# A change to a kernel

A Trainium2 kernel in raw Bass. Each change is traced through the code before it is run; then its result is given, and at the end why.

## The inputs

From the reference program:

~~~python
kernel_name = 'mk_macaron_d2_jaxref_r8_595ff7'
~~~

The reference program's inputs, by name, type and shape:

~~~text
L0_attn_x: float32 [4, 1024, 128]
L0_attn_Wq: float32 [128, 128]
L0_attn_Wk: float32 [128, 128]
L0_attn_Wv: float32 [128, 128]
L0_attn_Wo: float32 [128, 128]
L0_attn_norm_w: float32 [128]
L0_ffn_Wg: float32 [128, 8]
L0_ffn_W1: float32 [8, 128, 256]
L0_ffn_W2: float32 [8, 256, 128]
L1_attn_key_in: float32 [256, 4, 128]
L1_attn_value_in: float32 [256, 4, 128]
L1_attn_ln_g: float32 [128]
L1_attn_ln_b: float32 [128]
L1_attn_Wu: float32 [256, 128]
L1_attn_bu: float32 [256]
L1_attn_Wv: float32 [256, 128]
L1_attn_bv: float32 [256]
L1_attn_Wb: float32 [128, 128]
L1_attn_bb: float32 [128]
L1_attn_qqw: float32 [128]
L1_attn_qqb: float32 [128]
L1_attn_qkw: float32 [128]
L1_attn_qkb: float32 [128]
L1_attn_lqw: float32 [128]
L1_attn_lqb: float32 [128]
L1_attn_lkw: float32 [128]
L1_attn_lkb: float32 [128]
L1_attn_Wo: float32 [128, 256]
L1_attn_bo: float32 [128]
L1_attn_w_rel: float32 [127]
L1_ffn_Wr: float32 [8, 128]
L1_ffn_W1: float32 [8, 128, 512]
L1_ffn_b1: float32 [8, 512]
L1_ffn_W2: float32 [8, 512, 128]
L1_ffn_b2: float32 [8, 128]
~~~

## The kernel

This version passes the check below. Parts that the changes do not touch are left out, as marked.

~~~python
from contextlib import ExitStack
import concourse.bass as bass
from concourse import mybir
F32 = mybir.dt.float32
BF16 = mybir.dt.bfloat16
F16 = mybir.dt.float16
I32 = mybir.dt.int32
ALU = mybir.AluOpType
ACT = mybir.ActivationFunctionType
AX = mybir.AxisListType.X
ds = bass.ds
P = 128
E = 8
NMAX = 512
# ... lines 15 to 22 left out
def program(nc, d, out):
    B, L, D = d["x"].shape
    T = B * L
    NT = T // P
    NS = T // NMAX
    TPS = NMAX // P
# ... lines 29 to 35 left out
    with ctx:
# ... lines 37 to 40 left out
        def sems(stage, *names):
            return {n: sem(f"{stage}_{n}") for n in names}
        class Signals(dict):
            def at(self, name, count):
                return self[name], self.base[name] + count
        kinds = {}
        def layer_sems(kind, totals):
# ... lines 48 to 50 left out
            for n, total in totals.items():
                if n not in have:
                    have[n] = [sem(f"{kind}_{n}"), 0]
# ... lines 54 to 56 left out
        bank = [ctx.enter_context(nc.psum_tensor(f"bank{i}", [P, NMAX], F32)) for i in range(8)]
        x = sb("x", [P, NT, P])
        xn = sb("xn", [P, NT, P])
# ... lines 60 to 76 left out
        credit = sb("credit", [P, 32])
# ... lines 78 to 103 left out
        stats = sb("stats", [P, NT, 6])
        nwt = sb("nwt", [P, 16, NT])
# ... lines 106 to 134 left out
        token_no = {k: iotas[:, P * PART + NT * i:P * PART + NT * (i + 1)] for i, k in enumerate((2, 1))}
        slot_i = sb("slot_i", [P, 2, NT], I32)
# ... lines 137 to 139 left out
        token = sb("token", [P, NSLOT], I32)
        per_e = sb("per_e", [P, 6, E])
        per_ei = sb("per_ei", [P, 2, E], I32)
# ... lines 143 to 147 left out
        pair_e = sb("pair_e", [1, UNITS // BODY], I32)
# ... lines 149 to 184 left out
        for st, hi, lo, loads in ((st_w1_1, w1h1, w1l1, ("w1", 16 * 2)), (st_w2_1, w2h1, w2l1, ("w1b", 16 * E))):
            spec = "p a b -> p (a b)" if st is st_w1_1 else "p a b c -> p (a b c)"
            splits.append((st, hi[:].rearrange(spec), lo[:].rearrange(spec), loads))
        PIECES = E * F1 // SPLIT
        def split_high(act):
            for st, hi, lo, (q, v) in splits:
                act.wait_ge(ld[q], v)
                for i in range(PIECES):
                    o = slice(SPLIT * i, SPLIT * (i + 1))
                    nc.scalar.activation(hi[:, o], st[:, o], ACT.Copy).then_inc(pr["w1h"], 1)
            act.wait_ge(pr["w1l"], 2 * PIECES)
        def split_low(dve):
            for which, (st, hi, lo, loads) in enumerate(splits):
                for i in range(PIECES):
                    o = slice(SPLIT * i, SPLIT * (i + 1))
                    dve.wait_ge(pr["w1h"], PIECES * which + i + 1)
                    nc.vector.tensor_tensor(lo[:, o], st[:, o], hi[:, o], ALU.subtract).then_inc(pr["w1l"], 1)
        def rows_pool(pool):
# ... lines 203 to 206 left out
            def done(ins):
                nonlocal n
                n += 1
                ins.then_inc(pr["rows"], 1)
                pool.wait_ge(pr["rows"], n)
# ... lines 212 to 217 left out
            done(nc.gpsimd.tensor_tensor(f, f, a, ALU.subtract))
            done(nc.gpsimd.tensor_copy(b, f))
            done(nc.gpsimd.tensor_tensor(f, f, b, ALU.subtract))
# ... lines 221 to 227 left out
        S_NEG, S_VAL, S_T, S_Y, S_B, S_RS, S_NB = 3, 4, 6, 8, 10, 12, 14
        def newton(done, value, t, y, b, res):
            done(nc.vector.tensor_scalar(t.bitcast(I32), value.bitcast(I32), 1, None, ALU.logical_shift_right))
            done(nc.vector.tensor_scalar(y.bitcast(I32), t.bitcast(I32), -1.0, float(0x5F3759DF), ALU.mult, ALU.add))
            for i in range(NEWTON):
                done(nc.vector.tensor_tensor(t, y, y, ALU.mult))
                done(nc.vector.scalar_tensor_tensor(b, t, -0.5, value, ALU.mult, ALU.mult))
                done(nc.vector.scalar_tensor_tensor(res if i == NEWTON - 1 else y, b, 1.5, y, ALU.add, ALU.mult))
        NEWTON = 3
        RSQRT_STEPS = 2 + 3 * NEWTON
        def moments(dve, q, n, view, twice=False, last=None):
            def done(ins, wait=True):
                nonlocal n
                n += 1
                ins.then_inc(q, 1)
                if wait:
                    dve.wait_ge(q, n)
            def rows(i, k):
                return view(nwt[:, i:i + k, :]) if k > 1 else view(nwt[:, i:i + 1, :])
            one = lambda i: view(nwt[:, i:i + 1, :])
            st = lambda i: view(stats[:, :, i].unsqueeze(1))
            K = 2 if twice else 1
            done(nc.vector.tensor_tensor(one(0), st(1), st(4), ALU.add), False)
            done(nc.vector.tensor_tensor(one(1), st(1), st(4), ALU.subtract), False)
            done(nc.vector.tensor_tensor(one(2), st(2), st(5), ALU.add))
            done(nc.vector.tensor_scalar(one(S_NEG), one(0), -0.5, None, ALU.mult), False)
            done(nc.vector.scalar_tensor_tensor(one(S_T), one(1), 0.25, one(1), ALU.mult, ALU.mult), False)
            done(nc.vector.tensor_scalar(one(S_Y), one(2), 1.0 / P, 1e-5, ALU.mult, ALU.add))
            done(nc.vector.tensor_tensor(one(S_VAL), one(S_T), one(S_Y), ALU.add))
            if twice:
                done(nc.vector.tensor_scalar(one(S_VAL + 1), one(S_VAL), 1.0 + 1e-5, -1e-5, ALU.mult, ALU.add))
            newton(done, *(rows(i, K) for i in (S_VAL, S_T, S_Y, S_B, S_RS)))
            for k in range(K):
                done(nc.vector.tensor_tensor(one(S_NB + k), one(S_NEG), one(S_RS + k), ALU.mult), False)
            if twice:
                done(nc.vector.tensor_scalar(one(0), one(S_RS), 1.0, None, ALU.add), False)
            dve.wait_ge(q, n)
            return n
        MOMENTS = {1: 7 + RSQRT_STEPS + 1, 2: 8 + RSQRT_STEPS + 3}
        def tiles_view(a, b):
            return lambda ap: ap[:, :, a:b]
        def layernorm(src, dst, groups, source_ready=(), halves=False):
            s = layer_sems("ln", dict(stat=NT, chain=len(groups) * MOMENTS[1], scal=len(groups), norm=NT, turned=NS,
                                      copied=NS, high=NS * halves, low=NS * halves))
            at = [sum(groups[:g]) for g in range(len(groups) + 1)]
            s.update(src=src, dst=dst, groups=[(a, b) for a, b in zip(at, at[1:])], ready=source_ready, halves=halves)
            return s
# ... lines 275 to 294 stand in the diff
                if i >= 2:
                    pe.wait_ge(*s.at("copied", i - 1))
                for j in range(TPS):
                    last = nc.tensor.transpose(bank[i % 2][:, P * j:P * (j + 1)], s["dst"][:, TPS * i + j, :], ident)
                last.then_inc(s["turned"], 1)
                if i >= 2:
                    after(i - 2)
            after(NS - 2)
            return after(NS - 1)
        def ln_logits(pe, s, router):
            def logits(i):
                pe.wait_ge(*s.at("copied", i + 1))
                for t in range(TPS * i, TPS * (i + 1)):
                    last = nc.tensor.matmul(bank[6][:, E * t:E * t + E], xnT[:, P * t:P * t + P], router,
                                            start=True, stop=True)
                return last
            return logits
        def ln_scalar(act, s, after=None):
            def norms(i):
                for g, (a, b) in enumerate(s["groups"]):
                    if a <= TPS * i < b:
                        act.wait_ge(*s.at("scal", g + 1))
                for t in range(TPS * i, TPS * (i + 1)):
                    nc.scalar.activation(s["dst"][:, t, :], s["src"][:, t, :], ACT.Identity,
                                         bias=nwt[:, S_NB, t:t + 1], scale=nwt[:, S_RS, t:t + 1]).then_inc(s["norm"], 1)
            def evict(i):
                o = slice(NMAX * i, NMAX * (i + 1))
                if s["halves"]:
# ... lines 323 to 327 left out
                if after is not None and i >= 2:
                    after(i - 2)
            norms(0)
            for i in range(NS):
                if i + 1 < NS:
                    norms(i + 1)
                evict(i)
            if after is not None:
                after(NS - 2)
                after(NS - 1)
# ... lines 338 to 346 left out
        def over_e(a):
            return a.unsqueeze(2).to_broadcast([P, NT, E])
        def over_t(a):
            return a.unsqueeze(1).to_broadcast([P, NT, E])
        RINGS = dict(xT=2, act=2, low=2, down=4, y=2)
# ... lines 352 to 354 left out
        GROUP = NT // B
# ... lines 356 to 394 left out
        def moe(stage, ln, index, FC, w1, w2, wr, bias, top2, order, lg=None):
            K, n = (2 if top2 else 1), SLOT_TILES[2 if top2 else 1]
            s = layer_sems("moe", dict(logits=1, exp=1, ptT=2 - K, count=(2 - K) * (SEARCH + 1), thr=2 - K,
# ... lines 398 to 403 left out
            s["lg"] = bank[6][:, 0:256] if lg is None else lg
            s.update(ln=ln, FC=FC, w1=w1, w2=w2, wr=wr, bias=bias, top2=top2, index=index, order=order, K=K, tiles=n)
# ... lines 406 to 409 left out
            def take(words):
                nonlocal o
# ... lines 412 to 420 left out
        def moe_tensor(pe, s, weights=(), biases=False):
            FC, K, tiles = s["FC"], s["K"], s["tiles"]
            router = bank[6]
            if s["ln"] is not None:
# ... lines 425 to 427 left out
            if not s["top2"]:
# ... lines 429 to 432 left out
                for i in range(SEARCH):
                    pe.wait_ge(*s.at("route", ROUTE_SEARCH + SK * i + 2))
                    nc.tensor.matmul(bank[7][:, 256:259], same_expert, srch[:, 8:11], start=True, stop=True)\
                        .then_inc(s["count"], 1)
                end = ROUTE_SEARCH + SK * SEARCH
                pe.wait_ge(*s.at("route", end + 1))
                nc.tensor.matmul(bank[7][:, 256:257], same_expert, srch[:, 8:9], start=True, stop=True)\
                    .then_inc(s["count"], 1)
# ... lines 441 to 450 left out
            for q in range(2 * K):
                pe.wait_ge(*s.at("onehot", q + 1))
                for t in range(PART):
                    last = nc.tensor.matmul(bank[7][:, 0:tiles], lo_hot[q % 2][:, :, t], hi_tok[q % 2][:, 0:tiles, t],
# ... lines 455 to 504 left out
            def down(t, k, e, js=(0, 1)):
# ... lines 506 to 509 left out
                pe.wait_ge(*s.at("low", t + 1 + RING))
# ... lines 511 to 552 left out
        def moe_scalar(act, s, meanwhile=None):
            FC = s["FC"]
# ... lines 555 to 557 left out
            if meanwhile is not None:
                meanwhile(act)
            act.wait_ge(*s.at("placed", 3))
            def waits(t):
                act.wait_ge(*s.at("up", t + 1))
                act.wait_ge(*s.at("low", t + 1))
                act.wait_ge(*s.at("down", t + 1))
            def plain(t, k):
                waits(t)
                for i in range(FC // 2):
                    o = slice(NMAX * i, NMAX * (i + 1))
# ... lines 569 to 571 left out
            def biased(t, k, e):
                waits(t)
                for u in range(FC):
                    o = slice(W * u, W * u + W)
# ... lines 576 to 594 left out
        def moe_vector(dve, s, early=None):
            FC, chain, K, tiles = s["FC"], s["route"], s["K"], s["tiles"]
            n = 0
            def done(ins):
                nonlocal n
                n += 1
                ins.then_inc(chain, 1)
                dve.wait_ge(chain, n)
# ... lines 603 to 607 left out
            for q, v in [s.at("logits", 1)] if s["ln"] is not None else s["ready"]:
                dve.wait_ge(q, v)
            done(nc.vector.tensor_reduce(small[:, 0, :], lg, AX, ALU.max))
            done(nc.vector.tensor_tensor(v3(R_B), lg, over_e(small[:, 0, :]), ALU.subtract))
# ... lines 612 to 615 left out
            def first_largest(value, maximum, onehot, sc_a, sc_b):
                done(nc.vector.tensor_reduce(maximum, v3(value), AX, ALU.max))
                done(nc.vector.tensor_tensor(v3(sc_a), v3(value), over_e(maximum), ALU.is_equal))
# ... lines 619 to 621 left out
            def prefix_sums(ready):
# ... lines 623 to 627 left out
                done(nc.vector.tensor_tensor(rt[:, R_A, :], rt[:, R_INC, :], tot, ALU.subtract))
# ... lines 629 to 636 left out
            else:
                i32 = lambda a: a.bitcast(I32)
# ... lines 639 to 648 left out
                for i in range(SEARCH):
                    base = i * SK + ROUTE_SEARCH
                    nc.vector.tensor_tensor(i32(cand), i32(T_).to_broadcast([P, 3]), i32(bits), ALU.bitwise_or)\
                        .then_inc(chain, 1)
                    dve.wait_ge(chain, base + 1)
# ... lines 654 to 656 left out
                    last.then_inc(chain, 1)
                    nc.vector.tensor_scalar(i32(bits), i32(bits), 2, None, ALU.logical_shift_right).then_inc(chain, 1)
                    nc.vector.tensor_copy(kept[:, 3:4], T_)
                    dve.wait_ge(*s.at("count", i + 1))
                    nc.vector.scalar_tensor_tensor(kept[:, 0:3], bank[7][:, 256:259], CAP - 0.5, cand,
                                                   ALU.is_ge, ALU.mult).then_inc(chain, 1)
                    dve.wait_ge(chain, base + 4)
                    nc.vector.tensor_reduce(T_, kept, AX, ALU.max).then_inc(chain, 1)
                    dve.wait_ge(chain, base + 5)
                n += SK * SEARCH
                done(nc.vector.tensor_scalar(pjunk, pT, T_, None, ALU.is_gt, ALU.add, accum_out=cnt[:, 0:1]))
                dve.wait_ge(*s.at("count", SEARCH + 1))
                done(nc.vector.tensor_scalar(need, bank[7][:, 256:257], -1.0, float(CAP), ALU.mult, ALU.add))
# ... lines 670 to 681 left out
                done(nc.vector.scalar_tensor_tensor(rt[:, R_PM, :], rt[:, R_SEL, :], 1.0, rt[:, R_A, :],
                                                    ALU.subtract, ALU.add))
# ... lines 684 to 686 left out
                done(nc.vector.tensor_tensor(v3(R_C), v3(R_B), over_e(small[:, 3, :]), ALU.subtract))
# ... lines 688 to 696 left out
            done(nc.vector.tensor_scalar(per_ei[:, 0, :], total, float(ALIGN[K] - 1), None, ALU.add))
            done(nc.vector.tensor_scalar(per_ei[:, 1, :], per_ei[:, 0, :], bits_w, bits_w, ALU.logical_shift_right,
# ... lines 699 to 701 left out
            done(nc.vector.tensor_tensor(first, end, padded, ALU.subtract))
# ... lines 703 to 710 left out
            done(nc.vector.tensor_scalar(slot_hi[:, 0:K], slot_a[:, 0:K], ROUND, ROUND, ALU.add, ALU.subtract))
            done(nc.vector.scalar_tensor_tensor(slot_lo[:, 0:K], slot_hi[:, 0:K], -float(P), slot, ALU.mult, ALU.add))
            dve.wait_ge(ld["consts2"], 64)
            for q in range(2 * K):
                k, part = q // 2, slice(PART * (q % 2), PART * (q % 2) + PART)
                if q >= 2:
                    dve.wait_ge(*s.at("inv", q - 1))
                lo, hi = (a[:, k, part].unsqueeze(1) for a in (slot_lo, slot_hi))
                nc.vector.tensor_tensor(lo_hot[q % 2], iota, lo.to_broadcast([P, P, PART]), ALU.is_equal)
                done(nc.vector.tensor_tensor(hi_hot[:, 0:tiles], iota[:, 0:tiles], hi.to_broadcast([P, tiles, PART]),
                                             ALU.is_equal))
                done(nc.vector.tensor_tensor(hi_tok[q % 2][:, 0:tiles], hi_hot[:, 0:tiles],
                                             token_no[K][:, part].unsqueeze(1).to_broadcast([P, tiles, PART]), ALU.mult))
                nc.vector.memset(srch[:, 23:24], 0.0).then_inc(s["onehot"], 1)
            pairs = s["pairs"]
            done(nc.vector.tensor_tensor(tcmp, starts[:, 2 if K == 1 else 0].unsqueeze(2).to_broadcast([1, UNITS, E]),
                                         end[0:1].unsqueeze(1).to_broadcast([1, UNITS, E]), ALU.is_ge))
            done(nc.vector.tensor_reduce(tsum[:, 0], tcmp, AX, ALU.add))
            done(nc.vector.tensor_scalar(tsum[:, 1], tsum[:, 0], float(E - 1), None, ALU.min))
# ... lines 730 to 734 left out
            if K == 1:
                own, empty = rt[:, R_A, 0:tiles], rt[:, R_A, P:P + tiles]
                done(nc.vector.tensor_scalar(own, iota[:, 0:tiles, 0], float(P), row_of, ALU.mult, ALU.add))
                done(nc.vector.scalar_tensor_tensor(empty, bank[7][:, 0:tiles], 0.0, own, ALU.is_equal, ALU.mult))
                nc.vector.scalar_tensor_tensor(token[:, 0:tiles], bank[7][:, 0:tiles], T / 2, empty, ALU.add, ALU.add)\
                    .then_inc(s["idx"], 1)
            else:
                nc.vector.tensor_scalar(token[:, 0:tiles], bank[7][:, 0:tiles], T / 2, None, ALU.add).then_inc(s["idx"], 1)
# ... lines 743 to 747 left out
            def copy_turned(t, k):
# ... lines 749 to 751 left out
                if K == 1:
# ... lines 753 to 755 left out
                    nc.vector.tensor_tensor(xT[:, W:2 * W], ps, xT[:, 0:W], ALU.subtract).then_inc(s["xT"], 1)
# ... lines 757 to 759 left out
            def low(t, k):
                r = k % 2
                dve.wait_ge(*s.at("act", t + 1 + RING))
                nc.vector.tensor_tensor(s["hl16"][:, k % 4], s["h32"][:, r], s["hh"][:, k % 4], ALU.subtract)\
                    .then_inc(s["low"], 1)
            def finish(t, c, k):
                dve.wait_ge(*s.at("down", t + 1 + RINGS["down"]))
                turns = BODY // YRING * c + k // YRING
                if K == 1:
                    dve.wait_ge(scattered[k % YRING], SCATTERED[k % YRING][s["index"]] + 32 * turns)
                else:
                    dve.wait_ge(ystored[k % YRING], YSTORED[k % YRING][s["index"]] + 16 * turns)
                nc.vector.tensor_copy(ysb[:, k % YRING], bank[5 + k % 2][:, 0:W].rearrange("p (j n) -> p j n", j=2))\
                    .then_inc(s["y"], 1)
            if early is not None:
                early(dve)
            loops, rest = pairs // BODY, pairs % BODY
            copy_turned(0, 0)
            copy_turned(1, 1)
            low(0, 0)
            copy_turned(2, 2)
            with dve.Fori(0, loops) as c:
                for k in range(BODY):
                    t = BODY * c + k
                    copy_turned(t + 3, k + 3)
                    low(t + 1, k + 1)
                    finish(t, c, k)
            for k in range(rest):
                t = BODY * loops + k
                if k + 3 < rest:
                    copy_turned(t + 3, k + 3)
                if k + 1 < rest:
# ... lines 792 to 798 stand in the diff
                for i, t in enumerate(tiles):
                    at = QUAD * (K * quad + k) + i
                    if K == 1:
                        dve.wait_ge(loaded[quad // 2], 16 + 32 * (s["layer"] + 1))
                    else:
                        dve.wait_ge(brought[at % TOK], BROUGHT[s["index"]] + 16 * (at // TOK + 1))
                    if k:
                        dve.wait_ge(*s.at("half", QUAD * quad + i + 1))
# ... lines 807 to 828 stand in the diff
            for g in range(B):
                tiles = slice(GROUP * g, GROUP * (g + 1))
                sp.wait_ge(*ln.at("norm", GROUP * (g + 1)))
                sp.dma_start(rows[:, tiles], xn[:, tiles]).then_inc(filled, 16)
            sp.dma_start(rows[:, NT:], xn[:, 0:SLOT_TILES[1] - NT]).then_inc(filled, 16)
        def slots_sync(sp, s):
            sp.wait_ge(*s.at("sent", 16 * NT))
            for t in range(0, s["pairs"], 2):
                if t >= BODY:
                    sp.wait_ge(*s.at("turned", t - BODY + 2))
                n = tiles_of(1, t) + tiles_of(1, t + 1)
                sp.dma_start(s["xs"][:, 2 * (t % BODY):2 * (t % BODY) + n],
                             s["xdram"].rearrange("(t p) c -> p t c", p=P)[:, 2 * t:2 * t + n])                    .then_inc(fetched[t % BODY // 2], 16)
            for r in range(YRING):
                sp.wait_ge(scattered[r], SCATTERED[r][s["index"] + 1])
            for q in range(NT // QUAD):
                row = P * QUAD * q + (QUAD * q >= NT // 2)
                sp.dma_start(yhome[:, QUAD * q:QUAD * (q + 1)],
                             s["ydram"][row:row + P * QUAD].rearrange("(t p) n -> p t n", p=P)).then_inc(loaded[q // 2], 16)
        def moe_rows_sync(sp, s):
            for g in range(B):
                tiles = slice(GROUP * g, GROUP * (g + 1))
                rows = s["xdram"].rearrange("(t p) c -> p t c", p=P)[:, tiles]
                sp.wait_ge(*s.at("hl", 2 * g + 2))
                sp.dma_start(rows, xhl[:, tiles]).then_inc(s["xrow"], 16)
        def moe_sync(sp, s):
# ... lines 855 to 858 left out
        def moe_rows_pool(pool, s):
            for g in range(B):
                tiles = slice(GROUP * g, GROUP * (g + 1))
                pool.wait_ge(*s["ln"].at("norm", GROUP * (g + 1)))
                nc.gpsimd.tensor_copy(xhl[:, tiles, 0:P], xn[:, tiles]).then_inc(s["hl"], 1)
                pool.wait_ge(*s.at("hl", 2 * g + 1))
                nc.gpsimd.tensor_tensor(xhl[:, tiles, P:2 * P], xn[:, tiles], xhl[:, tiles, 0:P], ALU.subtract)\
                    .then_inc(s["hl"], 1)
        def moe_pool(pool, s, meanwhile=None):
            if s["ln"] is not None:
# ... lines 869 to 882 left out
            if meanwhile is not None:
# ... lines 884 to 886 left out
        def slots_pool(pool, s, meanwhile=None):
# ... lines 888 to 890 left out
            for t in range(NT):
                nc.gpsimd.indirect_dma_start(
                    out=s["xdram"], out_offset=bass.IndirectOffsetOnAxis(ap=slot_i[:, 0, t:t + 1], axis=0),
                    in_=xn[:, t, :], in_offset=None).then_inc(s["sent"], 16)
            if meanwhile is not None:
# ... lines 896 to 905 left out
        def moe_bring_all(pool, s):
            for quad in range(NT // QUAD):
                moe_bring(pool, s, quad)
        def moe_bring(pool, s, quad):
            K = s["K"]
            for k in range(K):
                for i, t in enumerate(s["order"][QUAD * quad:QUAD * (quad + 1)]):
                    at = QUAD * (K * quad + k) + i
                    if at >= TOK:
                        pool.wait_ge(*s.at("comb" if k == K - 1 else "half", QUAD * (quad - TOK // (QUAD * K)) + i + 1))
# ... lines 916 to 921 left out
        gl = sems("gla", "q", "qcopied", "f", "fused", "a", "products", "inverses", "chain", "update", "dve", "scaled",
# ... lines 923 to 930 left out
        for i, n in enumerate(("kt", "v", "am", "oT", "sq", "S", "tmp")):
# ... lines 932 to 935 left out
        gy = xn
        def gla_queries(pe, ln):
            def queries(i):
# ... lines 939 to 942 left out
                nc.tensor.matmul(bank[2 + i % 2][:], wqT[:], xnT[:, NMAX * i:NMAX * (i + 1)], start=True, stop=True)\
                    .then_inc(gl["q"], 1)
            return queries
        def gla_tensor(pe, ln):
            pe.wait_ge(*ln.at("high", NS))
            pe.wait_ge(*ln.at("low", NS))
            pe.wait_ge(pr["gla"], 4)
            A, KV, O, DS, Y, FB = (bank[0], bank[1]), (bank[2], bank[3]), bank[4], bank[5], bank[6], bank[7]
            pe.wait_ge(gl["qcopied"], NS + 2)
            def keys(half):
                pe.wait_ge(gl["fused"], half + 1)
                nc.tensor.matmul(FB[:], wkT[:], xnT[:, ds(NMAX * half, NMAX)], start=True, stop=True).then_inc(gl["f"], 1)
            def batch(b, last):
                def stage1(i):
                    n, k, c = CH * b + i, i // TPS, slice(P * (i % TPS), P * (i % TPS) + P)
                    tok = ds(2 * NMAX * b + P * i, P)
# ... lines 959 to 968 left out
                def stage2(i):
                    n = CH * b + i
                    tok = ds(2 * NMAX * b + P * i, P)
# ... lines 972 to 1001 left out
        def gla_queries_scalar(act):
            def queries(i):
                act.wait_ge(gl["q"], i + 1)
                nc.scalar.activation(ga["qT"][:, NMAX * i:NMAX * (i + 1)], bank[2 + i % 2][:], ACT.Silu)\
                    .then_inc(gl["qcopied"], 1)
            return queries
        def gla_scalar(act, ln):
# ... lines 1009 to 1015 left out
            def batch(b, last):
# ... lines 1017 to 1029 left out
                def copy3(i):
                    n = CH * b + i
                    act.wait_ge(gl["y"], n + 3)
                    nc.scalar.activation(gy[:, ds(n, 1), :], bank[6][:, 0:P].unsqueeze(1), ACT.Copy)
# ... lines 1034 to 1049 left out
        def gla_pool(pool):
            c, r, f, kn = (ga[n] for n in ("c", "r", "f", "k"))
            for b in range(B):
                for k in range(2):
                    half = 2 * b + k
                    q = ga["qT"][:, NMAX * half:NMAX * (half + 1)]
                    pool.wait_ge(gl["products"], half + 1)
                    nc.gpsimd.tensor_tensor(q, q, c[:, k], ALU.mult).then_inc(gl["chain"], 1)
                    nc.gpsimd.tensor_scalar(kn[:, k], f[:, k], 1.0, 1.0, ALU.subtract, ALU.mult).then_inc(gl["chain"], 1)
                    pool.wait_ge(gl["inverses"], half + 1)
                    pool.wait_ge(gl["chain"], 3 * half + 2)
                    nc.gpsimd.tensor_tensor(kn[:, k], kn[:, k], r[:, k], ALU.mult).then_inc(gl["chain"], 1)
                    pool.wait_ge(gl["chain"], 3 * half + 3)
                    first = lambda v: v.rearrange("p (j h f) -> p j h f", h=2, f=HALF)[:, :, 0]
                    middle = lambda v: first(v)[:, :, HALF - 1:HALF].to_broadcast([P, TPS, HALF])
# ... lines 1065 to 1067 left out
        def gla_credits(dve):
            for i, (q, v) in enumerate((("qcopied", 2), ("fused", 1), ("scaled", 2), ("act1", 2), ("am", 2), ("state", 1),
                                        ("act2", 1), ("st2", 2), ("y", 2), ("ycopied", 1))):
                nc.vector.memset(credit[:, i:i + 1], 0.0).then_inc(gl[q], v)
        def gla_vector(dve, next_ln):
# ... lines 1073 to 1079 left out
            nc.vector.tensor_tensor(wvl[:], wvT[:], wvh[:], ALU.subtract).then_inc(pr["gla"], 1)
            nc.vector.tensor_scalar(woTn[:], woT[:], normw[:, 0:1], None, ALU.mult).then_inc(pr["gla"], 1)
            def products(half, k, states):
                dve.wait_ge(gl["a"], half + 1)
                dve.wait_ge(gl["state"], states)
                for h in range(NMAX // HALF):
                    seg = slice(HALF * h, HALF * h + HALF)
# ... lines 1087 to 1092 left out
            def batch(b, last):
# ... lines 1094 to 1101 left out
                def state(i):
                    n = CH * b + i
                    e2 = c[:, i // TPS, P * (i % TPS) + P - 1:P * (i % TPS) + P]
                    nx = min(i + 1, CH - 1)
                    e1 = c[:, nx // TPS, P * (nx % TPS) + HALF - 1:P * (nx % TPS) + HALF]
# ... lines 1107 to 1109 left out
                    nc.vector.tensor_tensor(ga["tmp"][:, i % 2], cur, bank[5][:, 0:P], ALU.subtract).then_inc(gl["dve"], 1)
# ... lines 1111 to 1113 left out
                        .then_inc(gl["state"], 1)
                for i in range(CH + 1):
                    if i < CH:
                        mask(i)
                    if i >= 1:
                        state(i - 1)
                    if i == CH or (last and i >= 4):
                        continue
                    half, k = 2 * b + 1 + i // 4, (1 + i // 4) % 2
                    if i % 4 == 0:
                        products(half, k, CH * b + i + 1)
                    elif i % 4 == 1:
                        inverses(half, k)
            products(0, 0, 1)
            inverses(0, 0)
            with dve.Fori(0, B - 1) as b:
                batch(b, False)
            batch(B - 1, True)
            ms, rs = nwt[:, S_VAL, :], nwt[:, S_RS, :]
            n = 0
            def done(ins):
                nonlocal n
                n += 1
                ins.then_inc(gl["rs"], 1)
                dve.wait_ge(gl["rs"], n)
# ... lines 1139 to 1152 stand in the diff
        l6 = sems("logits6", "stat", "scal", "norm", "turned", "copied", "lg", "lgc", "hl", "xrow0", "xrow1")
        uv = arena[:, 0:4096].rearrange("p (k n f) -> p k n f", k=2, n=B)
        qk = arena[:, 4096:6144].rearrange("p (k n f) -> p k n f", k=2, n=B)
        bs = arena[:, 6144:7168].rearrange("p (k f) -> p k f", k=2)
        z = arena[:, 7168:9216].rearrange("p (k n f) -> p k n f", k=2, n=B)
        zT = arena[:, 9216:10240].rearrange("p (n c f) -> p n c f", n=B, c=2)
        junk = arena[:, 10240:11520].rearrange("p (a f) -> p a f", a=10)
        kern = sb("kern", [P, 4, 10])
        OFF = [0, 1, 3, 6]
        LAST = NJ - 1
        by_step = lambda ap: ap.rearrange("p (n j f) -> p j n f", n=B, f=P)
        x_step = x[:].rearrange("p (n j) f -> p j n f", n=B)
        step_tiles = lambda j: [NJ * n + j for n in range(B)]
        def gau_pool(pool):
            pool.wait_ge(ld["gau"], LD_GAU)
            for n in range(B):
                for i in range(2):
                    nc.gpsimd.tensor_scalar(rotqk[:, n, P * i:P * i + P], rot[:, n, :], cols[:, 3 + i:4 + i], 0.0,
                                            ALU.mult, ALU.add).then_inc(pr["gau"], 1)
                nc.gpsimd.tensor_copy(bias10[:, OFF[n]:OFF[n] + n + 1], wrel[:, 3 - n:4]).then_inc(pr["gau"], 1)
            nc.gpsimd.tensor_copy(wuvh[:], wuv).then_inc(pr["gau"], 1)
            pool.wait_ge(pr["gau"], 13)
            nc.gpsimd.tensor_tensor(wuvl[:], wuv, wuvh[:], ALU.subtract).then_inc(pr["gau"], 1)
        def gau_select(pool):
            nc.gpsimd.memset(rot_sel, 0.0).then_inc(au["sel"], 1)
# ... lines 1178 to 1181 left out
        def gau_rows(pool):
            n = 0
            def done(ins):
                nonlocal n
                n += 1
                ins.then_inc(au["rows"], 1)
                pool.wait_ge(au["rows"], n)
# ... lines 1189 to 1191 left out
            done(nc.gpsimd.tensor_tensor(rot_f, rot_f, rot_hi, ALU.subtract))
            done(nc.gpsimd.tensor_copy(rot_hi, rot_f))
            done(nc.gpsimd.tensor_copy(rot_rows[32:64], rot_hi[32:64]))
            done(nc.gpsimd.tensor_tensor(rot_f, rot_f, rot_hi, ALU.subtract))
# ... lines 1196 to 1204 left out
        def gau_scalar_bias(act):
            act.wait_ge(au["rb"], 1)
            for i in range(2):
                nc.scalar.activation(rot_f[:, NMAX * i:NMAX * (i + 1)], bank[2 + i][0:BR, :], ACT.Copy).then_inc(au["rb"], 1)
        def rows6_pool(pool, j):
            x6 = xn[:].rearrange("p (n j) f -> p j n f", n=B)[:, j]
# ... lines 1211 to 1215 left out
            nc.gpsimd.tensor_tensor(x6hl[:, j % 2, :, P:2 * P], x6, x6hl[:, j % 2, :, 0:P], ALU.subtract)\
# ... lines 1217 to 1229 left out
        def gau_tensor(pe, router):
# ... lines 1231 to 1237 left out
            def values(j):
                pe.wait_ge(au["low"], j + 1)
                for n in range(B):
                    at = B * j + n
                    ps = bank[1 + n % 2][:]
                    tok = slice(P * j + L * n, P * j + L * n + P)
# ... lines 1244 to 1275 left out
            def turn6(j):
# ... lines 1277 to 1283 left out
                for n, t in enumerate(step_tiles(j)):
                    last = nc.tensor.transpose(bank[0][:, P * n:P * n + P], xn[:, t, :], ident)
                last.then_inc(l6["turned"], 1)
            def outputs(j):
# ... lines 1288 to 1290 left out
                nc.tensor.matmul(bank[7][:].rearrange("p (n f) -> p n f", n=B), ones_bf[0:BR, 0:P],
                                 borow.unsqueeze(1).to_broadcast([BR, B, P]), start=True, stop=False)
# ... lines 1293 to 1319 left out
        def gau_scalar(act):
# ... lines 1321 to 1324 left out
            def norms(j):
                act.wait_ge(au["scal"], j + 1)
                if j >= 2:
                    act.wait_ge(au["turned"], j - 1)
                for n, t in enumerate(step_tiles(j)):
                    nc.scalar.activation(x2n[:, j % 2, n], x[:, t, :], ACT.Identity, bias=nwt[:, S_NB + 1, t:t + 1],
                                         scale=nwt[:, S_RS + 1, t:t + 1]).then_inc(au["norm"], 1)
                act.wait_ge(au["norm"], B * (j + 1))
                for n, t in enumerate(step_tiles(j)):
                    nc.scalar.activation(x[:, t, :], x[:, t, :], ACT.Identity, bias=nwt[:, S_NB, t:t + 1],
                                         scale=nwt[:, 0, t:t + 1]).then_inc(au["moved"], 1)
# ... lines 1336 to 1352 left out
            def norms6(j):
                act.wait_ge(l6["scal"], j + 1)
                for t in step_tiles(j):
                    nc.scalar.activation(xn[:, t, :], x[:, t, :], ACT.Identity, bias=nwt[:, S_NB, t:t + 1],
                                         scale=nwt[:, S_RS, t:t + 1]).then_inc(l6["norm"], 1)
# ... lines 1358 to 1390 left out
        def gau_vector(dve, s):
# ... lines 1392 to 1394 left out
            def done(ins):
                nonlocal steps
                steps += 1
                ins.then_inc(au["dve"], 1)
                dve.wait_ge(au["dve"], steps)
# ... lines 1400 to 1402 left out
            def scales(five, six):
                nonlocal chained
                both = [j for j in (six, five) if j is not None]
                if not both:
                    return
                if five is not None:
                    dve.wait_ge(au["stat"], B * (five + 1))
                if six is not None:
                    dve.wait_ge(l6["stat"], B * (six + 1))
                chained = moments(dve, au["chain"], chained, step_view(both), twice=True)
                if five is not None:
                    nc.vector.memset(credit[:, 16:17], 0.0).then_inc(au["scal"], 1)
                if six is not None:
                    nc.vector.memset(credit[:, 17:18], 0.0).then_inc(l6["scal"], 1)
            def stats5(tiles):
                for t in tiles:
                    nc.vector.bn_stats(stats[:, t, :], x[:, t, :]).then_inc(au["stat"], 1)
            def add(j):
# ... lines 1421 to 1425 left out
                for t in step_tiles(j):
                    nc.vector.bn_stats(stats[:, t, :], x[:, t, :]).then_inc(l6["stat"], 1)
            def low(j):
                dve.wait_ge(au["copied"], j + 1)
                dve.wait_ge(au["high"], j + 1)
                nc.vector.tensor_tensor(by_step(xl)[:, j], by_step(xnT)[:, j], by_step(xh)[:, j], ALU.subtract)\
                    .then_inc(au["low"], 1)
            def heads(j):
                par = j % 2
                dve.wait_ge(au["qkc"], 2 * j + 2)
                for n in range(B):
                    last = nc.vector.tensor_tensor(junk[:, OFF[n]:OFF[n] + n + 1],
                                                   qk[:, par, n, 0:P].unsqueeze(1).to_broadcast([P, n + 1, P]),
# ... lines 1439 to 1448 left out
                    for n in range(m, B):
                        i = OFF[n] + m
                        v, w, zn = uv[:, par, m, 0:EH], kk[:, i:i + 1], z[:, par, n]
                        if m == 0:
                            last = nc.vector.tensor_scalar(zn, v, w, None, ALU.mult)
                        else:
                            last = nc.vector.scalar_tensor_tensor(zn, v, w, zn, ALU.mult, ALU.add)
                    done(last)
                nc.vector.tensor_tensor(z[:, par], z[:, par], uv[:, par, :, EH:2 * EH], ALU.mult).then_inc(au["z"], 1)
                dve.wait_ge(au["z"], j + 1)
            for j in range(-3, NJ + 1):
                five = j + 3 if j + 3 < NJ else None
                six = j - 1 if 0 <= j - 1 < NJ else None
                if five is not None:
                    combine(dve, s, five, stats5)
                if six is not None:
                    add(six)
                scales(five, six)
                if 0 <= j + 2 < NJ:
                    low(j + 2)
                if 0 <= j + 1 < NJ:
                    heads(j + 1)
        W0 = dict(FC=FC0, w1=(w1h0, w1l0), w2=(w2h0, w2l0), wr=wr0[:], bias=False, top2=False)
        W1 = dict(FC=FC1, w1=(w1h1, w1l1), w2=(w2h1, w2l1), wr=wr1[:], bias=True, top2=True)
        in_order = list(range(NT))
# ... lines 1474 to 1483 stand in the diff
        stored = sem("stored")
        @block.sync
        def _(sp):
            load_sync(sp)
            fill_sync(sp, ln0)
            load_w2(sp)
            slots_sync(sp, moe0)
            slots_sync(sp, moe2)
            moe_rows_sync(sp, moe3)
            moe_sync(sp, moe3)
            rows6_sync(sp, moe6)
            moe_sync(sp, moe6)
            HALF_B = GROUP // 2
            for g in range(2 * B):
                sp.wait_ge(*moe6.at("comb", HALF_B * (g + 1)))
                sp.dma_start(out[g // 2].rearrange("(a p) n -> p a n", p=P)[:, HALF_B * (g % 2):HALF_B * (g % 2 + 1)],
                             x[:, HALF_B * g:HALF_B * (g + 1)]).then_inc(stored, 16)
            sp.wait_ge(stored, 16 * 2 * B)
        @block.gpsimd
        def _(pool):
            nc.gpsimd.memset(ones_bf[:], 1.0).then_inc(pr["pool"], 1)
            nc.gpsimd.memset(ones_f[:], 1.0).then_inc(pr["pool"], 1)
            nc.gpsimd.memset(eps[:], 0.5).then_inc(pr["pool"], 1)
            pool.wait_ge(ld["consts"], 32)
            nc.gpsimd.tensor_copy(strict_bf[:], consts[:, C_STRICT:C_STRICT + P]).then_inc(pr["pool"], 1)
# ... lines 1509 to 1514 left out
            nc.gpsimd.tensor_tensor(w1l0[:], st_w1_0, w1h0[:], ALU.subtract).then_inc(pr["w0l"], 1)
            nc.gpsimd.tensor_tensor(w2l0[:], st_w2_0, w2h0[:], ALU.subtract).then_inc(pr["w0l"], 1)
# ... lines 1517 to 1528 left out
        def _(dve):
            gla_credits(dve)
            for b in range(B):
                dve.wait_ge(loaded[b], 16)
                ln_stats(ln0, range(GROUP * b, GROUP * (b + 1)))
                ln_moments(dve, ln0, b)
            moe_vector(dve, moe0, split_low)
            combine_all(dve, moe0, ln1)
            dve.wait_ge(pr["gau"], 14)
            gla_vector(dve, ln2)
            dve.wait_ge(pr["rows"], ROWS_DONE)
            moe_vector(dve, moe2)
            combine_all(dve, moe2, ln3)
# ... lines 1542 to 1546 left out
        def _(act):
# ... lines 1548 to 1551 left out
            ln_scalar(act, ln1, gla_queries_scalar(act))
            gla_scalar(act, ln1)
            ln_scalar(act, ln2)
            moe_scalar(act, moe2)
            ln_scalar(act, ln3)
# ... lines 1557 to 1562 left out
        def _(pe):
            pe.wait_ge(ld["consts"], 32)
            moe_tensor(pe, moe0, [(pr["w0l"], 2)])
            ln_tensor(pe, ln1, gla_queries(pe, ln1))
            gla_tensor(pe, ln1)
# ... lines 1568 to 1574 left out
def kernel(**inputs):
# ... lines 1576 to 1601 left out
    T = a['L0_attn_x'].shape[0] * a['L0_attn_x'].shape[1]
    NT = T // P
# ... lines 1604 to 1606 left out
    iotas = np.ascontiguousarray(iotas.astype(np.float16)).view(np.uint16)
# ... lines 1608 to 1639 left out
~~~

## The check

Each version is built for the chip and then run in the instruction-level simulator with its race detector on. The run must end, and the outputs must be finite and agree with the reference within bounds. A version can fail by a data race, a semaphore race, a deadlock, NaN or inf, wrong values, a read of memory that it has not written, or a refusal by the build. The simulator fills memory that was never written with NaN and refuses most reads of bytes that still belong to an earlier tile.

## Change 1, to the kernel above

~~~diff
--- before.py
+++ after.py
@@ -275,20 +275,81 @@
         def ln_stats(s, tiles):
             for t in tiles:
                 nc.vector.bn_stats(stats[:, t, :], s["src"][:, t, :]).then_inc(s["stat"], 1)
+        def moments_by_steps(dve, s, g):
+            a, b = s["groups"][g]
+            q, n = s.at("chain", g * MOMENTS[1])
+            view = tiles_view(a, b)
+            def done(ins):
+                nonlocal n
+                n += 1
+                ins.then_inc(q, 1)
+            one = lambda i: view(nwt[:, i:i + 1, :])
+            st = lambda i: view(stats[:, :, i].unsqueeze(1))
+            value, t, y, h, res = (one(i) for i in (S_VAL, S_T, S_Y, S_B, S_RS))
+            dve.wait_ge(*s.at("stat", b))
+            done(nc.vector.tensor_tensor(one(0), st(1), st(4), ALU.add))
+            yield
+            done(nc.vector.tensor_tensor(one(1), st(1), st(4), ALU.subtract))
+            yield
+            done(nc.vector.tensor_tensor(one(2), st(2), st(5), ALU.add))
+            yield
+            dve.wait_ge(q, n)
+            done(nc.vector.tensor_scalar(one(S_NEG), one(0), -0.5, None, ALU.mult))
+            yield
+            done(nc.vector.scalar_tensor_tensor(t, one(1), 0.25, one(1), ALU.mult, ALU.mult))
+            yield
+            done(nc.vector.tensor_scalar(y, one(2), 1.0 / P, 1e-5, ALU.mult, ALU.add))
+            yield
+            dve.wait_ge(q, n)
+            done(nc.vector.tensor_tensor(value, t, y, ALU.add))
+            yield
+            dve.wait_ge(q, n)
+            done(nc.vector.tensor_scalar(t.bitcast(I32), value.bitcast(I32), 1, None, ALU.logical_shift_right))
+            yield
+            dve.wait_ge(q, n)
+            done(nc.vector.tensor_scalar(y.bitcast(I32), t.bitcast(I32), -1.0, float(0x5F3759DF), ALU.mult, ALU.add))
+            yield
+            for i in range(NEWTON):
+                dve.wait_ge(q, n)
+                done(nc.vector.tensor_tensor(t, y, y, ALU.mult))
+                yield
+                dve.wait_ge(q, n)
+                done(nc.vector.scalar_tensor_tensor(h, t, -0.5, value, ALU.mult, ALU.mult))
+                yield
+                dve.wait_ge(q, n)
+                done(nc.vector.scalar_tensor_tensor(res if i == NEWTON - 1 else y, h, 1.5, y, ALU.add, ALU.mult))
+                yield
+            dve.wait_ge(q, n)
+            done(nc.vector.tensor_tensor(one(S_NB), one(S_NEG), res, ALU.mult))
+            yield
+            dve.wait_ge(q, n)
+            nc.vector.memset(credit[:, 30:31], 0.0).then_inc(s["scal"], 1)
+        def finish_steps(chain):
+            for _ in chain:
+                pass
         def ln_moments(dve, s, g):
             a, b = s["groups"][g]
             q, base = s.at("chain", g * MOMENTS[1])
             dve.wait_ge(*s.at("stat", b))
             moments(dve, q, base, tiles_view(a, b))
             nc.vector.memset(credit[:, 30:31], 0.0).then_inc(s["scal"], 1)
-        def ln_halves(dve, s, blocks):
-            for i in blocks:
+        def ln_halves(dve, s, blocks, chain=iter(())):
+            def copy(i):
                 o = slice(NMAX * i, NMAX * (i + 1))
                 dve.wait_ge(*s.at("turned", i + 1))
                 nc.vector.tensor_copy(xnT[:, o], bank[i % 2][:]).then_inc(s["copied"], 1)
+                next(chain, None)
+            def low(i):
+                o = slice(NMAX * i, NMAX * (i + 1))
                 dve.wait_ge(*s.at("copied", i + 1))
                 dve.wait_ge(*s.at("high", i + 1))
                 nc.vector.tensor_tensor(xl[:, o], xnT[:, o], xh[:, o], ALU.subtract).then_inc(s["low"], 1)
+                next(chain, None)
+            copy(blocks[0])
+            for i in blocks[1:]:
+                copy(i)
+                low(i - 1)
+            low(blocks[-1])
         def ln_tensor(pe, s, after):
             for i in range(NS):
                 pe.wait_ge(*s.at("norm", TPS * (i + 1)))
@@ -792,7 +853,7 @@
                     low(t + 1, k + 1)
                 finish(t, loops, k)
         QUAD = 4
-        def combine(dve, s, quad, next_stats):
+        def combine(dve, s, quad, next_stats, chain=iter(())):
             K, tiles = s["K"], s["order"][QUAD * quad:QUAD * (quad + 1)]
             gates = [small[:, 3, :], small[:, 4, :]]
             for k in range(K):
@@ -807,22 +868,37 @@
                     y = yhome[:, t] if K == 1 else ytok[:, at % TOK]
                     nc.vector.scalar_tensor_tensor(x[:, t, :], y, gates[k][:, t:t + 1], x[:, t, :],
                                                    ALU.mult, ALU.add).then_inc(s["comb" if k == K - 1 else "half"], 1)
+                    next(chain, None)
             if next_stats is not None:
                 for i, t in enumerate(tiles):
                     dve.wait_ge(*s.at("comb", QUAD * quad + i + 1))
                     next_stats([t])
+                    next(chain, None)
         def combine_all(dve, s, next_ln=None):
-            for quad in range(NT // QUAD):
-                combine(dve, s, quad, None if next_ln is None else lambda tiles: ln_stats(next_ln, tiles))
-                if next_ln is not None:
-                    for g, (a, b) in enumerate(next_ln["groups"]):
-                        if b == QUAD * (quad + 1):
-                            ln_moments(dve, next_ln, g)
-                            if next_ln["halves"] and g:
-                                a, b = next_ln["groups"][g - 1]
-                                ln_halves(dve, next_ln, range(a // TPS, b // TPS))
-            if next_ln is not None and next_ln["halves"]:
-                a, b = next_ln["groups"][-1]
+            if next_ln is None:
+                for quad in range(NT // QUAD):
+                    combine(dve, s, quad, None)
+                return
+            count = lambda tiles: ln_stats(next_ln, tiles)
+            groups = next_ln["groups"]
+            last = len(groups) - 1
+            for quad in range(groups[0][1] // QUAD):
+                combine(dve, s, quad, count)
+            for g in range(1, last + 1):
+                chain = moments_by_steps(dve, next_ln, g - 1)
+                for quad in range(groups[g][0] // QUAD, groups[g][1] // QUAD):
+                    combine(dve, s, quad, count, chain)
+                finish_steps(chain)
+                if next_ln["halves"] and 2 <= g < last:
+                    a, b = groups[g - 2]
+                    ln_halves(dve, next_ln, range(a // TPS, b // TPS))
+            chain = moments_by_steps(dve, next_ln, last)
+            if next_ln["halves"]:
+                a, b = groups[last - 2][0], groups[last - 1][1]
+                ln_halves(dve, next_ln, range(a // TPS, b // TPS), chain)
+            finish_steps(chain)
+            if next_ln["halves"]:
+                a, b = groups[last]
                 ln_halves(dve, next_ln, range(a // TPS, b // TPS))
         def fill_sync(sp, ln):
             rows = xslots.rearrange("(t p) c -> p t c", p=P)
@@ -1139,14 +1215,19 @@
             dve.wait_ge(gl["ycopied"], NT + 1)
             done(nc.vector.tensor_scalar(ms, ga["ss"][:], 1.0 / P, 1e-6, ALU.mult, ALU.add))
             newton(done, ms, *(nwt[:, i, :] for i in (S_T, S_Y, S_B)), rs)
+            chain = iter(())
             for g, (a, b) in enumerate(next_ln["groups"]):
                 for t in range(a, b):
                     nc.vector.scalar_tensor_tensor(x[:, t, :], gy[:, t, :], rs[:, t:t + 1], x[:, t, :], ALU.mult, ALU.add)\
                         .then_inc(gl["add"], 1)
+                    next(chain, None)
                 for t in range(a, b):
                     dve.wait_ge(gl["add"], t + 1)
                     ln_stats(next_ln, [t])
-                ln_moments(dve, next_ln, g)
+                    next(chain, None)
+                finish_steps(chain)
+                chain = moments_by_steps(dve, next_ln, g)
+            finish_steps(chain)
         NJ = L // P
         au = sems("gau", "stat", "chain", "scal", "norm", "moved", "turned", "copied", "high", "low", "b", "bs", "uvp", "uv",
                   "qkp", "qkc", "dve", "z", "zt", "ztc", "o", "add", "rb", "sel", "rows")
@@ -1474,10 +1555,10 @@
         by_steps = [t for j in range(NJ) for t in step_tiles(j)]
         ln0 = layernorm(x, xn, [GROUP] * B, [(loaded[b], 16) for b in range(B)])
         moe0 = moe("moe0", ln0, 0, **W0, order=in_order)
-        ln1 = layernorm(x, xn, [8, 24], halves=True)
-        ln2 = layernorm(x, xn, [8, 8, 16])
+        ln1 = layernorm(x, xn, [8, 8, 8, 8], halves=True)
+        ln2 = layernorm(x, xn, [8, 8, 8, 8])
         moe2 = moe("moe2", ln2, 1, **W0, order=in_order)
-        ln3 = layernorm(x, xn, [8, 24])
+        ln3 = layernorm(x, xn, [8, 8, 8, 8])
         moe3 = moe("moe3", ln3, 2, **W1, order=by_steps)
         moe6 = moe("moe6", None, 3, **W1, order=in_order, lg=lg_row)
         moe6["ready"] = [(l6["lgc"], NJ)]
~~~

### Trace

1. The hunks in order.
 - `moments_by_steps` is new: a generator that issues the layernorm statistics chain one instruction per `next`. It touches `stats`, `nwt` rows 0 to 14, `credit[:, 30:31]`, and semaphores `chain`, `stat`, `scal`.
 - `finish_steps` drains such a generator.
 - `ln_halves` is split into `copy(i)` and `low(i)`, now staggered. It touches `xnT`, `xh`, `xl`, banks 0 and 1, and `turned`, `copied`, `high`, `low`.
 - `combine` takes a chain and advances it after each combine op and each `bn_stats`.
 - `combine_all` is rewritten: chain g-1 runs during the combines of group g, and the halves run later.
 - The end of `gla_vector` interleaves chain g-1 with group g's adds and statistics.
 - Groups of `ln1`, `ln2`, `ln3` become `[8, 8, 8, 8]`.

2. Sizes. `QUAD = 4`, `TPS = 4`, and the groups of ln1 sum to 32, so NT = 32 and NS = 8. With four groups, `at` = 0, 8, 16, 24, 32, and `last` = 3.

3. Does the generator increment `chain` as often as `MOMENTS[1]` says? First three, then three, then one (`value`) gives 7. The two integer steps give 9, Newton with 3 rounds of 3 gives 18, and `one(S_NB)` gives 19. `MOMENTS[1]` = 7 + 11 + 1 = 19. The base for group g is `g * MOMENTS[1]`, so group 3 runs from 57 to 76, the total registered by `len(groups) * MOMENTS[1]`. There are 19 yields after these and one after the last, so the body takes 20 steps, with the `scal` memset in the 20th resumption. The count closes.

4. Are the chain's own reads ordered behind its writes? Each dependent op sits behind `dve.wait_ge(q, n)`. The three ops `S_NEG`, `t`, `y` share one wait at n = base+3 and read rows 0, 1, 2, all written by then. `value` reads `t` and `y` behind base+6. The Trainium skill says the DRAIN does not make a same-engine read-after-write safe, so these waits matter. They are present at every such read.

5. Do interleaved ops collide with the chain? The chain uses `nwt` and `stats` columns of group g-1 only. Interleaved `bn_stats` writes `stats[:, t, :]` for t in group g. In `gla_vector`, `rs` is `nwt[:, S_RS, :]`, the same row as `res`. The adds of group g read `rs[:, t:t + 1]` for columns of group g, while the chain writes group g-1. The adds of group g-1 are complete, because `dve.wait_ge(gl["add"], t + 1)` stood before their statistics. Disjoint, closed.

6. Does ACT overwrite `gy = xn` too early for ln2? `norms(i)` waits `scal` g+1, whose chain waits `stat` b, which follows the completed adds of that group. Those adds are the last readers of `gy` in those tiles shown here. Closed.

7. Now the order between DVE and ACT for ln1, where `halves=True`. ACT runs `norms(0)`, then per i: `norms(i + 1)`, `evict(i)`, and `after(i - 2)` for i >= 2. `norms(i)` begins with `act.wait_ge(*s.at("scal", g + 1))` for the group holding tile 4i. So `norms(2)` needs scal 2, `norms(4)` needs scal 3, and `norms(6)` needs scal 4. The body of `evict` under `if s["halves"]:` is left out. The DVE code waits for `high` and reads `xh`, which it does not write, and this branch of the eviction function is the only visible place with room for that write.

8. DVE, first trips of `combine_all`. Quads 0 and 1 are combined with statistics. g=1: chain 0 during quads 2 and 3, finished, scal 1. No halves, since `2 <= g` fails. g=2: chain 1 during quads 4 and 5, finished, scal 2. Then `ln_halves` on `range(0, 2)`.
 - `copy(0)` needs turned 1: PE waits norm 4, from `norms(0)`. Met.
 - `copy(1)` needs turned 2, norm 8, from `norms(1)`. Met.
 - `low(0)` needs high 1: `evict(0)` follows `norms(1)`. Met.
 - `low(1)` needs high 2: `evict(1)` follows `norms(2)`, needing scal 2, already given. Met.

9. g=3: chain 2 during quads 6 and 7, finished, scal 3. `2 <= g < last` is false for g = 3. Then `chain = moments_by_steps(dve, next_ln, 3)` is created, not started, and `a, b = groups[last - 2][0], groups[last - 1][1]` gives 8 and 24. The call covers `range(2, 6)`, blocks 2, 3, 4, 5.
 - `copy(2)`: turned 3, norm 12, `copied` 1. Met. Chain step 1.
 - `copy(3)`: turned 4, norm 16 from `norms(3)`, which follows `evict(1)`. Met. Step 2.
 - `low(2)`: high 3 from `evict(2)` after `norms(3)`. Met. Step 3.
 - `copy(4)`: turned 5, norm 20 from `norms(4)`, scal 3. Met. Step 4.
 - `low(3)`: high 4 from `evict(3)` after `norms(4)`. Met. Step 5.
 - `copy(5)`: turned 6, norm 24 from `norms(5)`, same group, scal 3. Met. Step 6.
 - `low(4)`: high 5 from `evict(4)` after `norms(5)`. Met. Step 7.
 - `low(blocks[-1])` is `low(5)`: `dve.wait_ge(*s.at("high", i + 1))` waits high 6.

10. Can high 6 arrive? `evict(5)` stands after `norms(6)` in the ACT program (`if i + 1 < NS: norms(i + 1)` then `evict(i)`). `norms(6)` covers tiles 24 to 27, in group (24, 32), g = 3, so ACT waits scal 4. The fourth `scal` comes from the 20th resumption of chain 3. By `low(5)`, only 7 resumptions have happened, and `finish_steps(chain)` stands after the `ln_halves` call on DVE. So DVE waits for `high` 6, ACT waits for `scal` 4, and `scal` 4 is behind DVE's wait.

11. Could another path break the cycle? `scal` for this layer is incremented only by `moments_by_steps` here, and `gla_credits` gives no credit to it. The earlier version issued group g's moments before the halves of group g-1, so the eviction of the last block of g-1 always had its `scal`. The new call in the loop keeps that (halves of g-2 after scal g). Only the 8 to 24 call, reaching block 5, crosses it. Had `high` been counted elsewhere it would have to be in the left-out lines. The printed structure, with `halves` tested inside `evict`, places it on ACT.

12. Remaining places. ln2 and ln3 have no halves, so DVE does not wait on their ACT evictions inside these loops. `combine` inside ln3 with four groups: chain g-1 waits `stat` of tiles already issued. `blocks[1:]` on a range is legal. No new storage is added.

13. Weighing. Every data access examined is ordered. The cycle DVE `low(5)` → `high` 6 → ACT `evict(5)` behind `norms(6)` → `scal` 4 → DVE `finish_steps` depends on no timing and occurs in the first layernorm with halves, after moe0. The one reservation is the omitted body of `evict`. The forecast is a hang.

Verdict before the run: it deadlocks (chance of passing: 5 in 100).

### Result

The version deadlocked.

~~~text
DeadlockException: Deadlock detected!
simulate(): machine quiescent with 31 timeline(s) still parked — deadlock:
  core 0 I-133: parked on SemWait { wait: SyncWait { sync_type: semaphore, id: 232, ant_name: Some("moe_sent"), wait_mode: sem_ge_imm, wait_value: Some(1024), wait_reg: None }, receive_overhead_ns: 0 }
  core 0 I-3036: parked on SemWait { wait: SyncWait { sync_type: semaphore, id: 221, ant_name: Some("ln_high"), wait_mode: sem_ge_imm, wait_value: Some(6), wait_reg: None }, receive_overhead_ns: 7 }
  core 0 I-631: parked on SemWait { wait: SyncWait { sync_type: semaphore, id: 165, ant_name: Some("gla_products"), wait_mode: sem_ge_imm, wait_value: Some(1), wait_reg: None }, receive_overhead_ns: 35 }
[cut]
~~~

## Trying a fix

Steps 9 and 10 found it: the message's `ln_high` wait for 6 is DVE's `low(5)`, closing the 8 to 24 call while `scal` 4 is pending. The repair must drain chain 3 after `copy(5)`, before `low(5)`. The other `ln_halves` calls need no later `scal`.

~~~diff
--- before.py
+++ after.py
@@ -350,4 +350,5 @@
                 copy(i)
                 low(i - 1)
+            finish_steps(chain)
             low(blocks[-1])
         def ln_tensor(pe, s, after):
~~~

Chain 3 waits only for `stat` 32 and its own counts, so DVE gives `scal` 4 before `low(5)`; ACT can then run `norms(6)` and `evict(5)`. The later drain finds nothing, and the default chain is empty. The count stays 19 per group, and no storage is added. The remaining risk is a fault after ln1 that the deadlock hid, or an unprinted wait in `evict`; the printed orders for ln2 and ln3 look closed, so a pass is likely. Chance of passing: 90 in 100.

The patched version passed the check.

The run confirms that the drain before `low(5)` removes the deadlock; the patched version was not run on a chip. The patch cures the fault. It gives up one interleaved step, the one after `low(5)`. "must drain chain 3 after `copy(5)`" is too narrow: a drain before `copy(5)` would also serve, since `scal` 4 is only needed before `low(5)`. No other printed `ln_halves` call needs mending.

## Why change 1 failed

The rule comes from the code's waits: a `scal` increment that `evict` needs through its lookahead has to precede the VectorE wait for `high`. Before the change, `ln_moments` of group g stood before `ln_halves` of group g-1, which protected the boundary block. The Trainium skill, on debugging hangs, lists unsatisfiable semaphore waits as a cause of a hang, so a chip would hang too (not run).

The trace in hindsight. The forecast was right, and step 10 decided it. Step 9's seven advances recount correctly: copies 2, 3, 4, 5 and lows 2, 3, 4.

Step 3 has one slip, "There are 19 yields after these and one after the last": there are 19 yields in all, one per chain instruction, and the 20th resumption issues the memset. The total of 20 steps stands.

Steps 7 and 11 rested on the left-out body of `evict` for the `high` increment. The parked `ln_high` wait agrees with that placement, and the patched version, which only adds a drain of the chain ahead of `low(blocks[-1])`, supports it.

To carry over. When a statistics chain is spread among other work on one engine, check each blocking wait placed before the chain's end: if the other engine's program puts that signal behind work needing an increment that the chain has yet to give, the two engines wait on each other. Look first at the block before a group boundary, where a one-block lookahead crosses into the next group.
